# A change to a kernel

A Trainium2 kernel in raw Bass. Each change is traced through the code before it is run; then its result is given, and at the end why.

## The kernel

This version passes the check below. Parts that the changes do not touch are left out, as marked.

~~~python
from contextlib import ExitStack
import concourse.bass as bass
from concourse import mybir
F32 = mybir.dt.float32
I32 = mybir.dt.int32
ALU = mybir.AluOpType
ACT = mybir.ActivationFunctionType
AX_X = mybir.AxisListType.X
P = 128
UNROLL = 5
# ... lines 11 to 35 stand in the diff
    x_rows = x.rearrange("(p j) d -> p j d", j=J)
    out_rows = out.rearrange("(p j) d -> p j d", j=J)
    table_rows = table.rearrange("(p j) d -> p j d", j=J)
    with ExitStack() as ctx:
        def sb(name, shape, dt=F32):
            return ctx.enter_context(nc.sbuf_tensor(name, shape, dt))
        def ps(name, shape):
            return ctx.enter_context(nc.psum_tensor(name, shape, F32))
# ... lines 44 to 50 stand in the diff
        w_upd2_sb = sb("w_upd2_sb", [D, D])
        b_msg1_bc = sb("b_msg1_bc", [P, D])
        b_upd2_bc = sb("b_upd2_bc", [P, D])
        b_msg2_col = sb("b_msg2_col", [D, 1])
        b_upd1_col = sb("b_upd1_col", [D, 1])
        b_msg2_rep = sb("b_msg2_rep", [D, P])
        w_both = sb("w_both", [D, D])
# ... lines 58 to 99 stand in the diff
        dst_loaded = sem("dst_loaded")
        cols_loaded = sem("cols_loaded")
        x_loaded = [sem(f"x_loaded{k}") for k in range(UNROLL)]
        consts_made = sem("consts_made")
        iota_made = sem("iota_made")
        iota_moved = sem("iota_moved")
        prod_ready = sem("prod_ready")
        b_rep_made = sem("b_rep_made")
        both_made = sem("both_made")
        dve_step = sem("dve_step")
        bounds_made = sem("bounds_made")
        ranges_stored = sem("ranges_stored")
        base_loaded = sem("base_loaded")
# ... lines 113 to 119 left out
        h_made = sem("h_made")
        h_turned = sem("h_turned")
        h_t_made = sem("h_t_made")
        table_ready = sem("table_ready")
        update_ready = sem("update_ready")
        table_made = sem("table_made")
        update_made = sem("update_made")
        table_stored = [sem(f"table_stored{k}") for k in range(UNROLL)]
        pool_turns = sem("pool_turns")
        act_turns = sem("act_turns")
        index_loaded = [sem(f"index_loaded{k}") for k in range(UNROLL)]
        attr_loaded = [sem(f"attr_loaded{k}") for k in range(UNROLL)]
        gathered = [sem(f"gathered{k}") for k in range(UNROLL)]
        pre_ready = sem("pre_ready")
        summed = sem("summed")
        relued = sem("relued")
        masks_made = sem("masks_made")
        seg_ready = sem("seg_ready")
        accumulated = sem("accumulated")
        rel_made = sem("rel_made")
        wide_masks = sem("wide_masks")
        wide_ready = sem("wide_ready")
# ... lines 142 to 147 stand in the diff
        u_added = sem("u_added")
        u_relued = sem("u_relued")
# ... lines 150 to 156 stand in the diff
        block = ctx.enter_context(nc.Block())
        @block.sync
        def _(sp):
# ... lines 160 to 165 stand in the diff
            with sp.Fori(1, GBODIES) as i:
# ... lines 167 to 190 stand in the diff
                for k in range(UNROLL):
                    sp.wait_ge(out_stored[k], i * 16)
                    load_res(i, k)
        @block.gpsimd
        def _(pool):
            pool.memset(identity[:, :], 1.0).then_inc(pool_turns, 1)
            pool.wait_ge(pool_turns, 1)
# ... lines 198 to 211 stand in the diff
                for k in range(UNROLL):
                    pool.wait_ge(index_loaded[k], i * 16 + 16)
                    pool.sem_inc(pool_turns, 1)
                    for t in range(TILES):
                        pool.indirect_dma_start(rows[:, k, t, :], None, table,
                                                bass.IndirectOffsetOnAxis(index[:, k, t:t + 1], 0))\
                            .then_inc(gathered[k], 16)
            with pool.Fori(0, GBODIES) as i:
                for k in range(UNROLL):
                    pool.wait_ge(res_loaded[k], i * 16 + 16)
                    pool.tensor_tensor(x_res[:, k], x_res[:, k],
                                       b_upd2_bc[0:NP, :].unsqueeze(1).to_broadcast([NP, ROWS, D]), ALU.add)\
                        .then_inc(res_biased, 1)
        @block.tensor
        def _(pe):
# ... lines 227 to 245 stand in the diff
                for k in range(UNROLL):
                    if not last or k + 1 < UNROLL:
                        turn_h(i * UNROLL + (k + 1), (k + 1) % UNROLL)
                    node_products(i * UNROLL + k, k)
            turn_h(0, 0)
            with pe.Fori(0, GBODIES - 1) as i:
# ... lines 252 to 311 stand in the diff
                last.then_inc(o_ready, 1)
            def out_groups(i, last):
                for k in range(UNROLL):
                    if not last or k + 2 < UNROLL:
                        update_products(i * UNROLL + (k + 2), (k + 2) % UNROLL)
                    out_products(i * UNROLL + k, k)
            pe.wait_ge(edges_done, 1)
            update_products(0, 0)
            update_products(1, 1)
            with pe.Fori(0, GBODIES - 1) as i:
                out_groups(i, False)
            out_groups(GBODIES - 1, True)
        @block.scalar
        def _(act):
            for tile, source in W_LOADS:
                act.dma_start(tile, source).then_inc(w_loaded, 16)
            for credited in (h_made, u_relued, update_made, update_ready, h_turned, seg_ready, o_ready):
                act.sem_inc(credited, CREDIT)
            act.wait_ge(w_loaded, 16 * len(W_LOADS))
            act.wait_ge(consts_made, 2)
            def deviation(i):
                act.wait_ge(stats_made, i + 1)
                act.sem_inc(act_turns, 1)
                j = i * BLOCK
# ... lines 336 to 342 stand in the diff
                    last = act.activation(h[:, k, r, :], x_all[:, bass.ds(j, 1), :].rearrange("p a d -> p (a d)"),
# ... lines 344 to 350 stand in the diff
                               bias=b_upd1_col[:, :]).then_inc(update_made, 1)
            def node_groups(i, last):
                for k in range(UNROLL):
                    if not last or k + 2 < UNROLL:
                        if k + 2 == UNROLL:
                            act.wait_ge(scales_made, i + 2)
                            act.sem_inc(act_turns, 1)
                        normalise(i * UNROLL + (k + 2), (k + 2) % UNROLL)
                    if not last and k == 1:
                        deviation(i + 1)
                    update_out(i * UNROLL + k, k)
            deviation(0)
            act.wait_ge(scales_made, 1)
            normalise(0, 0)
            normalise(1, 1)
# ... lines 366 to 380 stand in the diff
                    if not last or k + 1 < UNROLL:
                        relu_u(i * UNROLL + (k + 1), (k + 1) % UNROLL)
                    store(i * UNROLL + k, k)
            relu_u(0, 0)
            with act.Fori(0, GBODIES - 1) as i:
                out_groups(i, False)
            out_groups(GBODIES - 1, True)
            for k in range(UNROLL):
                act.wait_ge(out_stored[k], 16 * GBODIES)
        @block.vector
# ... lines 391 to 396 stand in the diff
            dve.tensor_reduce(bounds[:, 1, :], dst_chunks, AX_X, ALU.max).then_inc(dve_step, 1)
            dve.wait_ge(bounds_made, 1)
            dve.wait_ge(dve_step, 1)
            dve.tensor_tensor(bounds[:, 2, :], bounds[:, 1, :], bounds[:, 0, :], ALU.subtract).then_inc(bounds_made, 1)
            def statistics(i, k):
                dve.wait_ge(x_loaded[k], i * 16 + 16)
                for r in range(ROWS):
                    j = (i * UNROLL + k) * ROWS + r
                    last = dve.bn_stats(stats[:, k * ROWS + r, :],
                                        x_all[:, bass.ds(j, 1), :].rearrange("p a d -> p (a d)"))
                last.then_inc(stats_taken, 1)
            def join_statistics(i):
                dve.wait_ge(stats_taken, i * UNROLL + UNROLL)
                _, mean_e, squares_e, _, mean_o, squares_o = (stats[:, :, q] for q in range(6))
                dve.tensor_tensor(mean_sum[:, :], mean_e, mean_o, ALU.add).then_inc(halves_joined, 1)
                dve.tensor_tensor(mean_gap[:, :], mean_e, mean_o, ALU.subtract).then_inc(halves_joined, 1)
                dve.tensor_tensor(squares[:, :], squares_e, squares_o, ALU.add).then_inc(halves_joined, 1)
                dve.wait_ge(halves_joined, i * 4 + 3)
                dve.tensor_tensor(mean_gap[:, :], mean_gap[:, :], mean_gap[:, :], ALU.mult).then_inc(halves_joined, 1)
                dve.wait_ge(halves_joined, i * 4 + 4)
                dve.scalar_tensor_tensor(squares[:, :], mean_gap[:, :], D / 4.0, squares[:, :], ALU.mult, ALU.add)\
                    .then_inc(stats_made, 1)
            def scales(i):
                dve.wait_ge(deviation_made, i + 1)
                block = rstd[:, bass.ds(i * BLOCK, BLOCK)]
                dve.reciprocal(block, block).then_inc(rstd_made, 1)
                dve.wait_ge(rstd_made, i + 1)
# ... lines 424 to 431 stand in the diff
                    dve.wait_ge(table_stored[k], i * 16)
                dve.wait_ge(table_ready, i * UNROLL + (k + 1))
                dve.tensor_tensor(table_out[:, k], seg[0:NP, k % 2, :].rearrange("p (r d) -> p r d", r=ROWS),
                                  b_msg1_bc[0:NP, :].unsqueeze(1).to_broadcast([NP, ROWS, D]), ALU.add)\
                    .then_inc(table_made, 1)
            def node_groups(i, first, last):
                between = {0: (0, 1, 2), 1: (3, 4)}
                for k in range(UNROLL):
                    if not last or k + 1 < UNROLL:
                        h_t_out(i * UNROLL + (k + 1), (k + 1) % UNROLL)
                    if not last:
                        for s in between.get(k, ()):
# ... lines 444 to 446 left out
                        if k == 2:
                            scales(i + 1)
                    table_rows_out(i, k, first)
            for k in range(UNROLL):
                statistics(0, k)
            join_statistics(0)
            scales(0)
            dve.wait_ge(w_loaded, 16 * len(W_LOADS))
            h_t_out(0, 0)
            node_groups(0, True, False)
            with dve.Fori(1, GBODIES - 1) as i:
                node_groups(i, False, False)
# ... lines 459 to 545 stand in the diff
            def out_groups(i, last):
                for k in range(UNROLL):
                    if not last or k + 1 < UNROLL:
                        add_update(i * UNROLL + (k + 1), (k + 1) % UNROLL)
                    add_residual(i * UNROLL + k, k)
            add_update(0, 0)
            with dve.Fori(0, GBODIES - 1) as i:
                out_groups(i, False)
            out_groups(GBODIES - 1, True)
def kernel(x, src, dst, edge_attr_64, L0_gnn_msg_w1, L0_gnn_msg_b1, L0_gnn_msg_w2, L0_gnn_msg_b2, L0_gnn_upd_w1,
           L0_gnn_upd_b1, L0_gnn_upd_w2, L0_gnn_upd_b2):
    import numpy as np
    import concourse.bacc as bacc
    from concourse.bass_utils import run_bass_kernel_spmd
    x, src, dst, attr = (np.asarray(a) for a in (x, src, dst, edge_attr_64))
# ... lines 561 to 563 left out
    e, k_attr = attr.shape
    chunks = e // CHUNK
    arrays = {
        "x": x,
        "src": src.reshape(chunks, TILES, P).transpose(0, 2, 1),
        "dst_rows": dst.reshape(chunks // UNROLL, UNROLL, CHUNK),
        "dst_cols": dst.reshape(chunks, TILES, P).transpose(2, 0, 1),
        "attr": attr.reshape(chunks, CHUNK, k_attr).transpose(0, 2, 1),
        "w_src": w1[:d], "w_attr": w1[d:], "b_msg1": b1.reshape(1, d), "w_msg2_t": w2.T, "b_msg2": b2.reshape(d, 1),
# ... lines 573 to 581 left out
~~~

## The check

Each version is built for the chip and then run in the instruction-level simulator with its race detector on. The run must end, and the outputs must be finite and agree with the reference within bounds. A version can fail by a data race, a semaphore race, a deadlock, NaN or inf, wrong values, a read of memory that it has not written, or a refusal by the build. The simulator fills memory that was never written with NaN and refuses most reads of bytes that still belong to an earlier tile.

## Change 1, to the kernel above

~~~diff
--- before.py
+++ after.py
@@ -11,25 +11,29 @@
 TILES = 5
 CHUNK = TILES * P
 WINDOW = 128
-WIDE = 512
+WIDE = 256
+EARLY = 15
 ROWS = 4
 EPS = 1e-5
-BACK = [1, 3, 2, 2, 2]
-CREDIT = 5
+BACK = [1, 2, 2, 2, 2]
+BACK_SIX = [2, 2, 2, 2, 2, 2]
+CREDIT = 6
+def after(step, back=0):
+    return step + (CREDIT + 1 - back)
 def gnn_layer(nc, x, src, dst_rows, dst_cols, attr, w_src, w_attr, b_msg1, w_msg2_t, b_msg2, w_node, w_agg, b_upd1,
               w_upd2, b_upd2, out):
     N, D = x.shape
     CHUNKS, K_ATTR, _ = attr.shape
-    BODIES = CHUNKS // UNROLL
+    BODIES = (CHUNKS - EARLY) // UNROLL
     NP = N // (ROWS * UNROLL * 5)
     J = N // NP
     GROUPS = J // ROWS
     GBODIES = GROUPS // UNROLL
     BLOCK = UNROLL * ROWS
     WINDOWS = -(-N // WIDE)
-    PADDED = WINDOWS * WIDE
+    PADDED = max(WINDOWS + 1, J * D // WIDE) * WIDE
     CP = dst_rows.shape[0]
-    assert D == P and CHUNKS % UNROLL == 0 and GROUPS % UNROLL == 0 and NP <= P and NP * J == N
+    assert D == P and CHUNKS % UNROLL == 0 and EARLY % UNROLL == 0 and EARLY < BODIES and GROUPS % UNROLL == 0 and NP <= P and NP * J == N
     assert N - 1 + WINDOW <= PADDED and J * D <= PADDED and CP * UNROLL == CHUNKS
     table = nc.dram_tensor("table", (N, D), F32, kind="Internal").ap()
     ranges = nc.dram_tensor("ranges", (2, CHUNKS), F32, kind="Internal").ap()
@@ -44,7 +48,7 @@
         def sem(name):
             return ctx.enter_context(nc.semaphore(name))
         w_src_sb = sb("w_src_sb", [D, D])
-        w_attr_sb = sb("w_attr_sb", [K_ATTR, D])
+        w_attr_sb = sb("w_attr_sb", [2 * K_ATTR, D])
         w_msg2_t_sb = sb("w_msg2_t_sb", [D, D])
         w_node_sb = sb("w_node_sb", [D, D])
         w_agg_sb = sb("w_agg_sb", [D, D])
@@ -58,42 +62,55 @@
         bias_both = sb("bias_both", [P, D])
         identity = sb("identity", [P, P])
         eps = sb("eps", [P, 1])
-        iota_sb = sb("iota_sb", [P, WIDE])
         sums = sb("sums", [P, PADDED])
         update = sb("update", [P, PADDED])
         x_all = sums[0:NP, 0:J * D].rearrange("p (j d) -> p j d", d=D)
-        dst_sb = sb("dst_sb", [P, CHUNKS, TILES], I32)
         dst_rel = sb("dst_rel", [P, CHUNKS, TILES])
+        dst_sb = dst_rel[:, :, :].bitcast(I32)
         bounds = sb("bounds", [CP, 3, UNROLL])
         base_bc = sb("base_bc", [P, CHUNKS])
-        span_row = sb("span_row", [1, CHUNKS])
-        base_row = sb("base_row", [1, CHUNKS], I32)
         span_max = sb("span_max", [1, 1])
         span_int = sb("span_int", [1, 1], I32)
         rel = sb("rel", [P, TILES])
         index = sb("index", [P, UNROLL, TILES], I32)
         rows = sb("rows", [P, UNROLL, TILES, D])
-        attrs = sb("attrs", [K_ATTR, UNROLL, CHUNK])
+        attr_space = sb("attr_space", [2 * K_ATTR, UNROLL * CHUNK])
+        attrs = attr_space[0:K_ATTR, :].rearrange("f (k e) -> f k e", k=UNROLL)
+        attrs_early = attr_space[K_ATTR:2 * K_ATTR, 0:CHUNK]
+        span_row = attr_space[K_ATTR:K_ATTR + 1, CHUNK:CHUNK + CHUNKS]
+        base_row = attr_space[K_ATTR:K_ATTR + 1, CHUNK + CHUNKS:CHUNK + 2 * CHUNKS].bitcast(I32)
         hidden = sb("hidden", [P, UNROLL, TILES * D])
-        masks = sb("masks", [P, TILES * WIDE])
-        mask = masks[:, 0:2 * TILES * WINDOW].rearrange("p (k t w) -> p k t w", k=2, t=TILES)
-        mask_wide = masks[:, :].rearrange("p (t w) -> p t w", t=TILES)
+        space = sb("space", [P, UNROLL * ROWS * D])
+        mask = space[:, 0:2 * TILES * WINDOW].rearrange("p (k t w) -> p k t w", k=2, t=TILES)
+        mask_wide = space[:, 0:TILES * WIDE].rearrange("p (t w) -> p t w", t=TILES)
+        h_early_t = space[:, 2 * CHUNK:3 * CHUNK]
+        h_early = space[:, 3 * CHUNK:4 * CHUNK].rearrange("p (t d) -> p t d", t=TILES)
         dst_chunks = hidden[0:CP].rearrange("p k f -> p (k f)").bitcast(I32).rearrange("p (k f) -> p k f", k=UNROLL)
+        index_early = sb("index_early", [P, EARLY, TILES], I32)
+        early = sb("early", [P, EARLY, TILES, D])
+        stats_early = sb("stats_early", [P, TILES, 6])
+        sum_early = sb("sum_early", [P, TILES])
+        gap_early = sb("gap_early", [P, TILES])
+        squares_early = sb("squares_early", [P, TILES])
+        rstd_early = sb("rstd_early", [P, TILES])
+        shift_early = sb("shift_early", [P, TILES])
         stats = sb("stats", [NP, BLOCK, 6])
         mean_sum = sb("mean_sum", [NP, BLOCK])
         mean_gap = sb("mean_gap", [NP, BLOCK])
         squares = sb("squares", [NP, BLOCK])
-        rstd = sb("rstd", [NP, J])
-        shift = sb("shift", [NP, J])
-        table_out = sb("table_out", [NP, UNROLL, ROWS, D])
-        x_res = table_out
+        rstd = attr_space[0:NP, CHUNK + 2 * CHUNKS:CHUNK + 2 * CHUNKS + J]
+        shift = attr_space[0:NP, CHUNK + 2 * CHUNKS + J:CHUNK + 2 * CHUNKS + 2 * J]
+        table_out = space[0:NP, :].rearrange("p (k r d) -> p k r d", k=UNROLL, r=ROWS)
+        iota_sb = space[:, 0:WIDE]
+        x_res = early[0:NP, 0:UNROLL, 0:ROWS, :]
         h = rows[0:NP, :, 0:ROWS, :]
         h_t = hidden[:, :, 0:ROWS * NP]
         u = h_t
         pre = ps("pre", [P, 2, 1024])
         seg = ps("seg", [P, 2, 512])
-        iota_ps = ps("iota_ps", [P, WIDE])
-        setup_ps = ps("setup_ps", [P, 2, P])
+        iota_ps = ps("iota_ps", [P, 512])
+        spare = ps("spare", [P, 512])
+        iota = iota_ps[:, 0:WIDE]
         bank = [pre[:, 0, 0:512], pre[:, 0, 512:1024], pre[:, 1, 0:512], pre[:, 1, 512:1024], iota_ps[:, :]]
         bank = [b[:, 0:ROWS * NP] for b in bank]
         w_loaded = sem("w_loaded")
@@ -142,6 +159,18 @@
         wide_added = sem("wide_added")
         sums_cleared = sem("sums_cleared")
         edges_done = sem("edges_done")
+        index_early_loaded = sem("index_early_loaded")
+        gathered_early = sem("gathered_early")
+        attr_early_loaded = sem("attr_early_loaded")
+        early_stats = sem("early_stats")
+        early_joined = sem("early_joined")
+        early_squares = sem("early_squares")
+        early_deviation = sem("early_deviation")
+        early_rstd = sem("early_rstd")
+        early_scales = sem("early_scales")
+        early_normal = sem("early_normal")
+        early_turned = sem("early_turned")
+        early_moved = sem("early_moved")
         res_loaded = [sem(f"res_loaded{k}") for k in range(UNROLL)]
         res_biased = sem("res_biased")
         u_ready = sem("u_ready")
@@ -150,7 +179,7 @@
         o_ready = sem("o_ready")
         o_made = sem("o_made")
         out_stored = [sem(f"out_stored{k}") for k in range(UNROLL)]
-        W_LOADS = [(w_src_sb[:, :], w_src), (w_attr_sb[:, :], w_attr), (w_msg2_t_sb[:, :], w_msg2_t),
+        W_LOADS = [(w_src_sb[:, :], w_src), (w_attr_sb[0:K_ATTR, :], w_attr), (w_attr_sb[K_ATTR:, :], w_attr), (w_msg2_t_sb[:, :], w_msg2_t),
                    (w_node_sb[:, :], w_node), (w_agg_sb[:, :], w_agg), (w_upd2_sb[:, :], w_upd2),
                    (b_msg1_bc[:, :], b_msg1.to_broadcast([P, D])), (b_upd2_bc[:, :], b_upd2.to_broadcast([P, D])),
                    (b_msg2_col[:, :], b_msg2), (b_upd1_col[:, :], b_upd1)]
@@ -160,6 +189,7 @@
             def load_x(i, k):
                 j = (i * UNROLL + k) * ROWS
                 sp.dma_start(x_all[:, bass.ds(j, ROWS), :], x_rows[:, bass.ds(j, ROWS), :]).then_inc(x_loaded[k], 16)
+            sp.dma_start(index_early[:, :, :], src[0:EARLY].rearrange("c p t -> p c t")).then_inc(index_early_loaded, 16)
             sp.dma_start(dst_chunks, dst_rows).then_inc(dst_loaded, 16)
             for k in range(UNROLL):
                 load_x(0, k)
@@ -167,24 +197,36 @@
                 for k in range(UNROLL):
                     sp.wait_ge(x_loaded[k], i * 16)
                     load_x(i, k)
-            sp.dma_start(dst_sb[:, :, :], dst_cols).then_inc(cols_loaded, 16)
+            sp.dma_start(dst_sb, dst_cols).then_inc(cols_loaded, 16)
             sp.wait_ge(bounds_made, 2)
             sp.dma_start(ranges[0].rearrange("(p k) -> p k", k=UNROLL), bounds[:, 0, :]).then_inc(ranges_stored, 16)
             sp.dma_start(ranges[1].rearrange("(p k) -> p k", k=UNROLL), bounds[:, 2, :]).then_inc(ranges_stored, 16)
             sp.wait_ge(ranges_stored, 32)
             sp.dma_start(base_bc[:, :], ranges[0:1, :].to_broadcast([P, CHUNKS])).then_inc(base_loaded, 16)
-            sp.dma_start(span_row[:, :], ranges[1:2, :]).then_inc(base_loaded, 16)
-            with sp.Fori(0, BODIES) as i:
-                for k in range(UNROLL):
-                    c = i * UNROLL + k
-                    sp.wait_ge(summed, c + 1)
+            sp.dma_start(span_row, ranges[1:2, :]).then_inc(base_loaded, 16)
+            with sp.Fori(0, GBODIES) as i:
+                for k in range(UNROLL):
+                    g = i * UNROLL + k
+                    sp.wait_ge(table_made, after(g))
+                    sp.dma_start(table_rows[:, bass.ds(g * ROWS, ROWS), :], table_out[:, k]).then_inc(table_stored[k], 16)
+            def load_chunks(i, n, steps):
+                for k in range(UNROLL):
+                    c = i * UNROLL + (k + EARLY)
+                    sp.wait_ge(summed, after(n + k, steps))
                     sp.dma_start(index[:, k, :], src[bass.ds(c, 1)].rearrange("a p t -> p (a t)"))\
                         .then_inc(index_loaded[k], 16)
                     sp.dma_start(attrs[:, k, :], attr[bass.ds(c, 1)].rearrange("a f e -> f (a e)"))\
                         .then_inc(attr_loaded[k], 16)
+            with sp.Fori(0, EARLY) as i:
+                load_chunks(i, i * (UNROLL + 1), UNROLL + 1)
+                sp.wait_ge(summed, after(i * (UNROLL + 1), 1))
+                sp.dma_start(attrs_early, attr[bass.ds(i, 1)].rearrange("a f e -> f (a e)")).then_inc(attr_early_loaded, 16)
+            with sp.Fori(EARLY, BODIES) as i:
+                load_chunks(i, i * UNROLL + EARLY, UNROLL)
             def load_res(i, k):
                 j = (i * UNROLL + k) * ROWS
                 sp.dma_start(x_res[:, k], x_rows[:, bass.ds(j, ROWS), :]).then_inc(res_loaded[k], 16)
+            sp.wait_ge(early_normal, EARLY)
             for k in range(UNROLL):
                 load_res(0, k)
             with sp.Fori(1, GBODIES) as i:
@@ -198,14 +240,13 @@
             pool.affine_select(out=identity[:, :], in_=identity[:, :], compare_op=ALU.is_equal, fill=0.0, base=0,
                                pattern=[[-1, P]], channel_multiplier=1).then_inc(consts_made, 1)
             pool.memset(eps[:, :], EPS).then_inc(consts_made, 1)
-            pool.iota(iota_sb[:, :], pattern=[[1, WIDE]], base=0, channel_multiplier=0,
+            pool.iota(iota_sb, pattern=[[1, WIDE]], base=0, channel_multiplier=0,
                       allow_small_or_imprecise_dtypes=True).then_inc(iota_made, 1)
-            with pool.Fori(0, GBODIES) as i:
-                for k in range(UNROLL):
-                    g = i * UNROLL + k
-                    pool.wait_ge(table_made, g + CREDIT + 1)
-                    pool.sem_inc(pool_turns, 1)
-                    pool.dma_start(table_rows[:, bass.ds(g * ROWS, ROWS), :], table_out[:, k]).then_inc(table_stored[k], 16)
+            pool.wait_ge(index_early_loaded, 16)
+            for c in range(EARLY):
+                for t in range(TILES):
+                    pool.indirect_dma_start(early[:, c, t, :], None, x, bass.IndirectOffsetOnAxis(index_early[:, c, t:t + 1], 0))\
+                        .then_inc(gathered_early, 16)
             for k in range(UNROLL):
                 pool.wait_ge(table_stored[k], 16 * GBODIES)
             with pool.Fori(0, BODIES) as i:
@@ -227,19 +268,19 @@
             pe.wait_ge(w_loaded, 16 * len(W_LOADS))
             pe.wait_ge(consts_made, 2)
             def turn_h(g, k):
-                pe.wait_ge(h_made, g + CREDIT + 1)
-                pe.wait_ge(h_t_made, g + CREDIT + 1 - BACK[k])
+                pe.wait_ge(h_made, after(g))
+                pe.wait_ge(h_t_made, after(g, BACK[k]))
                 for r in range(ROWS):
                     last = pe.transpose(pre[:, k % 2, r * NP:(r + 1) * NP], h[:, k, r, :], identity[0:NP, 0:NP])
                 last.then_inc(h_turned, 1)
             def node_products(g, k):
-                pe.wait_ge(h_t_made, g + CREDIT + 1)
-                pe.wait_ge(table_made, g + CREDIT + 1 - BACK[k])
+                pe.wait_ge(h_t_made, after(g))
+                pe.wait_ge(table_made, after(g, BACK[k]))
                 for r in range(ROWS):
                     last = pe.matmul(seg[0:NP, k % 2, r * D:(r + 1) * D], h_t[:, k, r * NP:(r + 1) * NP],
                                      w_src_sb[:, :], start=True, stop=True)
                 last.then_inc(table_ready, 1)
-                pe.wait_ge(update_made, g + CREDIT + 1 - BACK[k])
+                pe.wait_ge(update_made, after(g, BACK[k]))
                 pe.matmul(pre[:, k % 2, 512:512 + ROWS * NP], w_node_sb[:, :], h_t[:, k, :],
                           start=True, stop=True).then_inc(update_ready, 1)
             def node_groups(i, last):
@@ -252,60 +293,94 @@
                 node_groups(i, False)
             node_groups(GBODIES - 1, True)
             pe.wait_ge(b_rep_made, 1)
-            pe.matmul(setup_ps[:, 0, :], w_msg2_t_sb[:, :], w_agg_sb[:, :], start=True, stop=True)
-            pe.matmul(setup_ps[:, 1, :], b_msg2_rep[:, :], w_agg_sb[:, :], start=True, stop=True).then_inc(prod_ready, 1)
-            def attr_products(i, k):
+            pe.matmul(spare[:, 0:D], w_msg2_t_sb[:, :], w_agg_sb[:, :], start=True, stop=True)
+            pe.matmul(spare[:, D:2 * D], b_msg2_rep[:, :], w_agg_sb[:, :], start=True, stop=True).then_inc(prod_ready, 1)
+            def attr_products(i, n, k, back):
                 pe.wait_ge(attr_loaded[k], i * 16 + 16)
-                pe.wait_ge(summed, i * UNROLL + (k + CREDIT + 1 - BACK[k]))
+                pe.wait_ge(summed, after(n + k, back[k]))
                 for t in range(TILES):
-                    last = pe.matmul(pre[:, k % 2, t * D:(t + 1) * D], attrs[:, k, t * P:(t + 1) * P], w_attr_sb[:, :],
-                                     start=True, stop=True)
+                    last = pe.matmul(pre[:, k % 2, t * D:(t + 1) * D], attrs[:, k, t * P:(t + 1) * P],
+                                     w_attr_sb[0:K_ATTR, :], start=True, stop=True)
                 last.then_inc(pre_ready, 1)
-            def segment_sums(i, k):
-                pe.wait_ge(masks_made, i * UNROLL + (k + 1))
-                pe.wait_ge(accumulated, i * UNROLL + (k + CREDIT + 1 - BACK[k]))
+            def early_products(i, n):
+                pe.wait_ge(attr_early_loaded, i * 16 + 16)
+                pe.wait_ge(early_moved, i * 2 + 2)
+                pe.wait_ge(summed, after(n + UNROLL, 2))
+                for t in range(TILES):
+                    pe.matmul(pre[:, UNROLL % 2, t * D:(t + 1) * D], attrs_early[:, t * P:(t + 1) * P],
+                              w_attr_sb[K_ATTR:, :], start=True, stop=False)
+                    last = pe.matmul(pre[:, UNROLL % 2, t * D:(t + 1) * D], h_early_t[:, t * P:(t + 1) * P],
+                                     w_src_sb[:, :], start=False, stop=True)
+                last.then_inc(pre_ready, 1)
+            def turn_early(i, k):
+                if k == 2:
+                    pe.wait_ge(early_normal, i + 1)
+                    for t in range(TILES - 1):
+                        last = pe.transpose(spare[:, t * P:(t + 1) * P], h_early[:, t, :], identity[:, :])
+                    last.then_inc(early_turned, 1)
+                if k == 3:
+                    pe.wait_ge(early_moved, i * 2 + 1)
+                    pe.transpose(spare[:, 0:P], h_early[:, TILES - 1, :], identity[:, :]).then_inc(early_turned, 1)
+            def hidden_slot(k):
+                return k if k < UNROLL else 2
+            def segment_sums(n, k, back):
+                pe.wait_ge(masks_made, n + (k + 1))
+                pe.wait_ge(accumulated, after(n + k, back[k]))
                 for t in range(TILES):
                     pe.matmul(seg[:, k % 2, WINDOW:2 * WINDOW], bias_both[:, :], mask[:, k % 2, t, :],
                               start=(t == 0), stop=(t == TILES - 1))
-                pe.wait_ge(relued, i * UNROLL + (k + 1))
+                pe.wait_ge(relued, n + (k + 1))
                 for t in range(TILES):
-                    last = pe.matmul(seg[:, k % 2, 0:WINDOW], hidden[:, k, t * D:(t + 1) * D], mask[:, k % 2, t, :],
-                                     start=(t == 0), stop=(t == TILES - 1))
+                    last = pe.matmul(seg[:, k % 2, 0:WINDOW], hidden[:, hidden_slot(k), t * D:(t + 1) * D],
+                                     mask[:, k % 2, t, :], start=(t == 0), stop=(t == TILES - 1))
                 last.then_inc(seg_ready, 1)
-            def wide_sums(i, k, w):
-                pe.wait_ge(relued, i * UNROLL + (k + 1))
-                pe.wait_ge(wide_masks, (i * UNROLL + k) * WINDOWS + w + 1)
-                for t in range(TILES):
-                    pe.matmul(seg[:, 0, :], hidden[:, k, t * D:(t + 1) * D], mask_wide[:, t, :], start=(t == 0), stop=(t == TILES - 1))
-                for t in range(TILES):
-                    last = pe.matmul(seg[:, 1, :], bias_both[:, :], mask_wide[:, t, :],
-                                     start=(t == 0), stop=(t == TILES - 1))
-                last.then_inc(wide_ready, 1)
+            def wide_sums(n, k):
+                with pe.Fori(0, WINDOWS) as w:
+                    pe.wait_ge(relued, n + (k + 1))
+                    pe.wait_ge(wide_masks, (n + k) * WINDOWS + w + 1)
+                    for t in range(TILES):
+                        pe.matmul(seg[:, 0, 0:WIDE], hidden[:, hidden_slot(k), t * D:(t + 1) * D], mask_wide[:, t, :],
+                                  start=(t == 0), stop=(t == TILES - 1))
+                    for t in range(TILES):
+                        last = pe.matmul(seg[:, 1, 0:WIDE], bias_both[:, :], mask_wide[:, t, :],
+                                         start=(t == 0), stop=(t == TILES - 1))
+                    last.then_inc(wide_ready, 1)
+            def edge_steps(i, n, steps, wide):
+                back = BACK if steps == UNROLL else BACK_SIX
+                for k in range(steps):
+                    if k < UNROLL:
+                        attr_products(i, n, k, back)
+                    else:
+                        early_products(i, n)
+                    if wide:
+                        wide_sums(n, k)
+                    elif k > 0:
+                        segment_sums(n, k - 1, back)
+                    if steps > UNROLL:
+                        turn_early(i, k)
+                if not wide:
+                    segment_sums(n, steps - 1, back)
+            def edge_loops(wide):
+                with pe.Fori(0, EARLY) as i:
+                    edge_steps(i, i * (UNROLL + 1), UNROLL + 1, wide)
+                with pe.Fori(EARLY, BODIES) as i:
+                    edge_steps(i, i * UNROLL + EARLY, UNROLL, wide)
             pe.wait_ge(both_made, 2)
-            pe.wait_ge(update_made, GROUPS + CREDIT)
+            pe.wait_ge(update_made, after(GROUPS - 1))
             pe.wait_ge(span_known, 1)
             span = pe.value_load(span_int[0:1, 0:1], min_val=0, max_val=N)
             with pe.If(span < WINDOW):
-                with pe.Fori(0, BODIES) as i:
-                    for k in range(UNROLL):
-                        attr_products(i, k)
-                        if k > 0:
-                            segment_sums(i, k - 1)
-                    segment_sums(i, UNROLL - 1)
+                edge_loops(wide=False)
             with pe.Else():
-                with pe.Fori(0, BODIES) as i:
-                    for k in range(UNROLL):
-                        attr_products(i, k)
-                        with pe.Fori(0, WINDOWS) as w:
-                            wide_sums(i, k, w)
+                edge_loops(wide=True)
             def update_products(g, k):
-                pe.wait_ge(u_added, g + 1)
+                pe.wait_ge(u_added, after(g, UNROLL))
                 pe.matmul(bank[k], w_both[:, :],
                           sums[:, 0:N].rearrange("f (p j) -> f j p", j=J)[:, bass.ds(g * ROWS, ROWS), :],
                           start=True, stop=True).then_inc(u_ready, 1)
             def out_products(g, k):
-                pe.wait_ge(u_relued, g + CREDIT + 1)
-                pe.wait_ge(o_made, g + CREDIT + 1 - BACK[k])
+                pe.wait_ge(u_relued, after(g))
+                pe.wait_ge(o_made, after(g, BACK[k]))
                 for r in range(ROWS):
                     last = pe.matmul(seg[0:NP, k % 2, r * D:(r + 1) * D], u[:, k, r * NP:(r + 1) * NP], w_upd2_sb[:, :],
                                      start=True, stop=True)
@@ -336,7 +411,7 @@
                 act.activation(rstd[:, bass.ds(j, BLOCK)], squares[:, :], ACT.Sqrt,
                                scale=1.0 / D, bias=eps[0:NP, :]).then_inc(deviation_made, 1)
             def normalise(g, k):
-                act.wait_ge(h_turned, g + 1)
+                act.wait_ge(h_turned, after(g, UNROLL))
                 act.sem_inc(act_turns, 1)
                 for r in range(ROWS):
                     j = g * ROWS + r
@@ -344,7 +419,7 @@
                                           ACT.Relu, scale=rstd[:, bass.ds(j, 1)], bias=shift[:, bass.ds(j, 1)])
                 last.then_inc(h_made, 1)
             def update_out(g, k):
-                act.wait_ge(update_ready, g + CREDIT + 1)
+                act.wait_ge(update_ready, after(g))
                 act.sem_inc(act_turns, 1)
                 act.activation(update[:, 0:N].rearrange("f (p j) -> f j p", j=J)[:, bass.ds(g * ROWS, ROWS), :],
                                pre[:, k % 2, 512:512 + ROWS * NP].rearrange("f (r p) -> f r p", r=ROWS), ACT.Identity,
@@ -366,15 +441,34 @@
             with act.Fori(0, GBODIES - 1) as i:
                 node_groups(i, False)
             node_groups(GBODIES - 1, True)
-            with act.Fori(0, BODIES) as i:
-                for k in range(UNROLL):
-                    act.wait_ge(summed, i * UNROLL + (k + CREDIT + 1))
-                    act.activation(hidden[:, k, :], hidden[:, k, :], ACT.Relu).then_inc(relued, 1)
+            def relu_hidden(n, k):
+                slot = k if k < UNROLL else 2
+                act.wait_ge(summed, after(n + k))
+                act.activation(hidden[:, slot, :], hidden[:, slot, :], ACT.Relu).then_inc(relued, 1)
+            def early_h(i, k):
+                if k == 0:
+                    act.wait_ge(early_squares, i + 1)
+                    act.activation(rstd_early[:, :], squares_early[:, :], ACT.Sqrt, scale=1.0 / D, bias=eps[:, :])\
+                        .then_inc(early_deviation, 1)
+                if k == 1:
+                    act.wait_ge(early_scales, i + 1)
+                    act.sem_inc(act_turns, 1)
+                    for t in range(TILES):
+                        last = act.activation(h_early[:, t, :], early[:, bass.ds(i, 1), t, :].rearrange("p a d -> p (a d)"),
+                                              ACT.Relu, scale=rstd_early[:, t:t + 1], bias=shift_early[:, t:t + 1])
+                    last.then_inc(early_normal, 1)
+            with act.Fori(0, EARLY) as i:
+                for k in range(UNROLL + 1):
+                    relu_hidden(i * (UNROLL + 1), k)
+                    early_h(i, k)
+            with act.Fori(EARLY, BODIES) as i:
+                for k in range(UNROLL):
+                    relu_hidden(i * UNROLL + EARLY, k)
             def store(g, k):
-                act.wait_ge(o_made, g + CREDIT + 1)
+                act.wait_ge(o_made, after(g))
                 act.dma_start(out_rows[:, bass.ds(g * ROWS, ROWS), :], x_res[:, k]).then_inc(out_stored[k], 16)
             def relu_u(g, k):
-                act.wait_ge(u_added, g + CREDIT + 1)
+                act.wait_ge(u_added, after(g))
                 act.activation(u[:, k], u[:, k], ACT.Relu).then_inc(u_relued, 1)
             def out_groups(i, last):
                 for k in range(UNROLL):
@@ -391,6 +485,8 @@
         def _(dve):
             for credited in (summed, accumulated, h_t_made, table_made, u_added, o_made):
                 dve.sem_inc(credited, CREDIT)
+            dve.wait_ge(iota_made, 1)
+            dve.tensor_copy(iota, iota_sb).then_inc(iota_moved, 1)
             dve.memset(update[:, N:PADDED], 0.0)
             dve.wait_ge(dst_loaded, 16)
             dve.tensor_reduce(bounds[:, 0, :], dst_chunks, AX_X, ALU.min).then_inc(bounds_made, 1)
@@ -424,8 +520,8 @@
                 dve.scalar_tensor_tensor(shift[:, bass.ds(i * BLOCK, BLOCK)], mean_sum[:, :], -0.5, block,
                                          ALU.mult, ALU.mult).then_inc(scales_made, 1)
             def h_t_out(g, k):
-                dve.wait_ge(h_turned, g + CREDIT + 1)
-                dve.wait_ge(update_ready, g + 1)
+                dve.wait_ge(h_turned, after(g))
+                dve.wait_ge(update_ready, after(g, UNROLL))
                 dve.tensor_copy(h_t[:, k, :], pre[:, k % 2, 0:ROWS * NP]).then_inc(h_t_made, 1)
             def table_rows_out(i, k, first):
                 if not first:
@@ -459,87 +555,131 @@
             node_groups(GBODIES - 1, False, True)
             dve.tensor_copy(b_msg2_rep[:, :], b_msg2_col[:, 0:1].to_broadcast([D, P])).then_inc(b_rep_made, 1)
             dve.wait_ge(base_loaded, 32)
-            dve.tensor_copy(base_row[:, :], base_bc[0:1, :]).then_inc(dve_step, 1)
-            dve.tensor_reduce(span_max[:, :], span_row[:, :], AX_X, ALU.max).then_inc(dve_step, 1)
+            dve.tensor_copy(base_row, base_bc[K_ATTR:K_ATTR + 1, :]).then_inc(dve_step, 1)
+            dve.tensor_reduce(span_max[:, :], span_row, AX_X, ALU.max).then_inc(dve_step, 1)
             dve.wait_ge(dve_step, 3)
             dve.tensor_copy(span_int[:, :], span_max[:, :]).then_inc(span_known, 1)
-            dve.wait_ge(h_made, GROUPS + CREDIT)
+            dve.wait_ge(h_made, after(GROUPS - 1))
             dve.memset(sums[:, :], 0.0).then_inc(sums_cleared, 1)
             dve.wait_ge(cols_loaded, 16)
-            dve.tensor_tensor(dst_rel[:, :, :], dst_sb[:, :, :],
+            dve.tensor_tensor(dst_rel[:, :, :], dst_sb,
                               base_bc[:, :].unsqueeze(2).to_broadcast([P, CHUNKS, TILES]), ALU.subtract)\
                 .then_inc(dve_step, 1)
-            def sum_rows(i, k):
-                dve.wait_ge(gathered[k], i * (16 * TILES) + 16 * TILES)
-                dve.wait_ge(pre_ready, i * UNROLL + (k + 1))
-                dve.tensor_tensor(hidden[:, k, :], pre[:, k % 2, 0:TILES * D],
-                                  rows[:, k].rearrange("p t d -> p (t d)"), ALU.add).then_inc(summed, 1)
-            def make_masks(i, k):
-                dve.wait_ge(seg_ready, i * UNROLL + (k + CREDIT + 1 - BACK[k]))
-                c = i * UNROLL + k
-                dve.tensor_tensor(mask[:, k % 2], iota_ps[:, 0:WINDOW].unsqueeze(1).to_broadcast([P, TILES, WINDOW]),
+            def sum_rows(i, n, k):
+                dve.wait_ge(pre_ready, n + (k + 1))
+                if k < UNROLL:
+                    dve.wait_ge(gathered[k], i * (16 * TILES) + 16 * TILES)
+                    dve.tensor_tensor(hidden[:, k, :], pre[:, k % 2, 0:TILES * D],
+                                      rows[:, k].rearrange("p t d -> p (t d)"), ALU.add).then_inc(summed, 1)
+                else:
+                    dve.tensor_tensor(hidden[:, 2, :].rearrange("p (t d) -> p t d", t=TILES),
+                                      pre[:, k % 2, 0:TILES * D].rearrange("p (t d) -> p t d", t=TILES),
+                                      b_msg1_bc[:, :].unsqueeze(1).to_broadcast([P, TILES, D]), ALU.add)\
+                        .then_inc(summed, 1)
+            def early_rows(i, k):
+                if k == 0:
+                    for t in range(TILES):
+                        last = dve.bn_stats(stats_early[:, t, :], early[:, bass.ds(i, 1), t, :].rearrange("p a d -> p (a d)"))
+                    last.then_inc(early_stats, 1)
+                    dve.wait_ge(early_stats, i + 1)
+                    _, mean_e, squares_e, _, mean_o, squares_o = (stats_early[:, :, q] for q in range(6))
+                    dve.tensor_tensor(sum_early[:, :], mean_e, mean_o, ALU.add).then_inc(early_joined, 1)
+                    dve.tensor_tensor(gap_early[:, :], mean_e, mean_o, ALU.subtract).then_inc(early_joined, 1)
+                    dve.tensor_tensor(squares_early[:, :], squares_e, squares_o, ALU.add).then_inc(early_joined, 1)
+                    dve.wait_ge(early_joined, i * 4 + 3)
+                    dve.tensor_tensor(gap_early[:, :], gap_early[:, :], gap_early[:, :], ALU.mult).then_inc(early_joined, 1)
+                    dve.wait_ge(early_joined, i * 4 + 4)
+                    dve.scalar_tensor_tensor(squares_early[:, :], gap_early[:, :], D / 4.0, squares_early[:, :],
+                                             ALU.mult, ALU.add).then_inc(early_squares, 1)
+                if k == 1:
+                    dve.wait_ge(early_deviation, i + 1)
+                    dve.reciprocal(rstd_early[:, :], rstd_early[:, :]).then_inc(early_rstd, 1)
+                    dve.wait_ge(early_rstd, i + 1)
+                    dve.scalar_tensor_tensor(shift_early[:, :], sum_early[:, :], -0.5, rstd_early[:, :],
+                                             ALU.mult, ALU.mult).then_inc(early_scales, 1)
+                if k == 3:
+                    dve.wait_ge(early_turned, i * 2 + 1)
+                    dve.tensor_copy(h_early_t[:, 0:(TILES - 1) * P], spare[:, 0:(TILES - 1) * P]).then_inc(early_moved, 1)
+                if k == 4:
+                    dve.wait_ge(early_turned, i * 2 + 2)
+                    dve.tensor_copy(h_early_t[:, (TILES - 1) * P:TILES * P], spare[:, 0:P]).then_inc(early_moved, 1)
+            def make_masks(c, n, k, back):
+                dve.wait_ge(seg_ready, after(n + k, back[k]))
+                dve.tensor_tensor(mask[:, k % 2], iota[:, 0:WINDOW].unsqueeze(1).to_broadcast([P, TILES, WINDOW]),
                                   dst_rel[:, bass.ds(c, 1), :].rearrange("p a t -> p (a t)").unsqueeze(2)
                                   .to_broadcast([P, TILES, WINDOW]), ALU.is_equal).then_inc(masks_made, 1)
-            def accumulate(i, k):
-                base = dve.value_load(base_row[0:1, bass.ds(i * UNROLL + k, 1)], min_val=0, max_val=N - 1)
-                dve.wait_ge(seg_ready, i * UNROLL + (k + CREDIT + 1))
-                dve.wait_ge(accumulated, i * UNROLL + (k + CREDIT))
+            def accumulate(c, n, k):
+                base = dve.value_load(base_row[0:1, bass.ds(c, 1)], min_val=0, max_val=N - 1)
+                dve.wait_ge(seg_ready, after(n + k))
+                dve.wait_ge(accumulated, after(n + k, 1))
                 for total, part in ((sums, 0), (update, WINDOW)):
                     columns = total[:, bass.ds(base, WINDOW)]
                     last = dve.tensor_tensor(columns, seg[:, k % 2, part:part + WINDOW], columns, ALU.add)
                 last.then_inc(accumulated, 1)
-            def accumulate_wide(n, w):
-                dve.wait_ge(wide_ready, n + 1)
-                for total, part in ((sums, 0), (update, 1)):
-                    columns = total[:, bass.ds(w * WIDE, WIDE)]
-                    last = dve.tensor_tensor(columns, seg[:, part, :], columns, ALU.add)
-                last.then_inc(wide_added, 1)
+            def accumulate_wide(c, n, k):
+                dve.tensor_scalar(rel[:, :], dst_rel[:, bass.ds(c, 1), :].rearrange("p a t -> p (a t)"),
+                                  base_bc[:, bass.ds(c, 1)], None, ALU.add).then_inc(rel_made, 1)
+                with dve.Fori(0, WINDOWS) as w:
+                    m = (n + k) * WINDOWS + w
+                    dve.wait_ge(rel_made, m + n + (k + 1))
+                    dve.tensor_tensor(mask_wide, iota.unsqueeze(1).to_broadcast([P, TILES, WIDE]),
+                                      rel[:, :].unsqueeze(2).to_broadcast([P, TILES, WIDE]), ALU.is_equal)\
+                        .then_inc(wide_masks, 1)
+                    dve.wait_ge(wide_masks, m + 1)
+                    dve.tensor_scalar(rel[:, :], rel[:, :], -float(WIDE), None, ALU.add).then_inc(rel_made, 1)
+                    dve.wait_ge(wide_ready, m + 1)
+                    for total, part in ((sums, 0), (update, 1)):
+                        columns = total[:, bass.ds(w * WIDE, WIDE)]
+                        last = dve.tensor_tensor(columns, seg[:, part, 0:WIDE], columns, ALU.add)
+                    last.then_inc(wide_added, 1)
+                    dve.wait_ge(wide_added, m + 1)
+            def edge_steps(i, n, steps, wide):
+                back = BACK if steps == UNROLL else BACK_SIX
+                def chunk(k):
+                    return i * UNROLL + (k + EARLY) if k < UNROLL else i
+                for k in range(steps):
+                    if not wide:
+                        make_masks(chunk(k), n, k, back)
+                    sum_rows(i, n, k)
+                    if steps > UNROLL:
+                        early_rows(i, k)
+                    if wide:
+                        accumulate_wide(chunk(k), n, k)
+                    elif k > 0:
+                        accumulate(chunk(k - 1), n, k - 1)
+                if not wide:
+                    accumulate(chunk(steps - 1), n, steps - 1)
+            def edge_loops(wide):
+                with dve.Fori(0, EARLY) as i:
+                    edge_steps(i, i * (UNROLL + 1), UNROLL + 1, wide)
+                with dve.Fori(EARLY, BODIES) as i:
+                    edge_steps(i, i * UNROLL + EARLY, UNROLL, wide)
             dve.wait_ge(prod_ready, 1)
-            dve.tensor_copy(w_both[:, :], setup_ps[:, 0, :]).then_inc(both_made, 1)
-            dve.tensor_copy(bias_both[:, :], setup_ps[:, 1, :]).then_inc(both_made, 1)
-            dve.wait_ge(update_made, GROUPS + CREDIT)
-            dve.wait_ge(iota_made, 1)
-            dve.tensor_copy(iota_ps[:, :], iota_sb[:, :]).then_inc(iota_moved, 1)
+            dve.tensor_copy(w_both[:, :], spare[:, 0:D]).then_inc(both_made, 1)
+            dve.tensor_copy(bias_both[:, :], spare[:, D:2 * D]).then_inc(both_made, 1)
+            dve.wait_ge(update_made, after(GROUPS - 1))
             dve.wait_ge(span_known, 1)
             dve.wait_ge(sums_cleared, 1)
             dve.wait_ge(iota_moved, 1)
             dve.wait_ge(dve_step, 4)
+            for k in range(UNROLL):
+                dve.wait_ge(table_stored[k], 16 * GBODIES)
+            dve.wait_ge(gathered_early, 16 * EARLY * TILES)
             span = dve.value_load(span_int[0:1, 0:1], min_val=0, max_val=N)
             with dve.If(span < WINDOW):
-                with dve.Fori(0, BODIES) as i:
-                    for k in range(UNROLL):
-                        make_masks(i, k)
-                        sum_rows(i, k)
-                        if k > 0:
-                            accumulate(i, k - 1)
-                    accumulate(i, UNROLL - 1)
+                edge_loops(wide=False)
             with dve.Else():
-                with dve.Fori(0, BODIES) as i:
-                    for k in range(UNROLL):
-                        sum_rows(i, k)
-                        c = i * UNROLL + k
-                        dve.tensor_copy(rel[:, :], dst_sb[:, bass.ds(c, 1), :].rearrange("p a t -> p (a t)"))\
-                            .then_inc(rel_made, 1)
-                        with dve.Fori(0, WINDOWS) as w:
-                            n = c * WINDOWS + w
-                            dve.wait_ge(rel_made, n + c + 1)
-                            dve.tensor_tensor(mask_wide, iota_ps[:, :].unsqueeze(1).to_broadcast([P, TILES, WIDE]),
-                                              rel[:, :].unsqueeze(2).to_broadcast([P, TILES, WIDE]), ALU.is_equal)\
-                                .then_inc(wide_masks, 1)
-                            dve.wait_ge(wide_masks, n + 1)
-                            dve.tensor_scalar(rel[:, :], rel[:, :], -float(WIDE), None, ALU.add).then_inc(rel_made, 1)
-                            accumulate_wide(n, w)
-                            dve.wait_ge(wide_added, n + 1)
+                edge_loops(wide=True)
             dve.drain().then_inc(edges_done, 1)
             def add_update(g, k):
                 dve.wait_ge(u_ready, g + 1)
-                dve.wait_ge(o_ready, g + 1)
+                dve.wait_ge(o_ready, after(g, UNROLL))
                 dve.tensor_tensor(u[:, k].rearrange("f (r p) -> f r p", r=ROWS),
                                   bank[k].rearrange("f (r p) -> f r p", r=ROWS),
                                   update[:, 0:N].rearrange("f (p j) -> f j p", j=J)[:, bass.ds(g * ROWS, ROWS), :],
                                   ALU.add).then_inc(u_added, 1)
             def add_residual(g, k):
-                dve.wait_ge(o_ready, g + CREDIT + 1)
+                dve.wait_ge(o_ready, after(g))
                 dve.wait_ge(res_biased, g + 1)
                 dve.tensor_tensor(x_res[:, k], seg[0:NP, k % 2, :].rearrange("p (r d) -> p r d", r=ROWS),
                                   x_res[:, k], ALU.add).then_inc(o_made, 1)
~~~

### Trace

1. Hunks in order:
- Constants: `WIDE` 256, `EARLY` 15, `BACK[1]` 3 to 2, `BACK_SIX`, `CREDIT` 6, `after()`, and new `BODIES` and `PADDED`.
- SBUF: `dst_sb`, `iota_sb`, `table_out`, `rstd`, `shift`, `span_row`, `base_row`, `x_res` become views; `early` and its statistics are new.
- PSUM: `iota_ps` and `spare` take a bank each.
- Twelve semaphores, and a second `w_attr` load.
- SP: early index load, table stores, chunk loads with an early attr load.
- Pool: early gathers from `x`; its table stores leave.
- PE, ACT, DVE: bodies of six steps, then of five.

2. Sizes. N is not printed. The old asserts need `J * D` = 12800 <= `PADDED`, `N - 1 + WINDOW <= PADDED` and NP <= 128, so N is about 12300 to 12600; take N=12500: NP=125, J=100, GROUPS=25, GBODIES=5. New WINDOWS=49 and PADDED=max(50, 50)*256=12800; N-1+128=12627 fits. `CP` <= 128 bounds CHUNKS at 640, and 625 is taken as the demanding case.

3. Does SBUF hold it? Bytes per partition: `sums` and `update` 102400; `dst_rel` 12500; `base_bc` 2500; `early` 38400; `rows`, `attr_space`, `hidden` 38400; `space` 10240; twelve 512-byte constants 6144. That is 210584. Small ones: `stats` 480, three of 80, `index_early` 300, `index` 100, early statistics 220, others about 100, giving 212024. Rounding each to 32 bytes adds about 360. The Trainium skill's SBUF page gives about 208 KiB usable. It fits by about 450 bytes; CHUNKS=640 would add 360 more and still fit. PSUM is 4+2+1+1 = 8 banks, exactly full.

4. `attr_space`, 3200 words. Is any view overwritten early? `attrs` is partitions 0..63 (K_ATTR taken as 64); `attrs_early` partitions 64..127, columns 0..639; `span_row` 640..1264 and `base_row` 1265..1889 on partition 64; `rstd` and `shift` 1890..2089 on 0..124. Only `attrs` meets `rstd`/`shift`. SP issues attr loads after `sp.wait_ge(table_made, after(24))`. The last table row follows `h_t_made`, `h_turned`, `h_made`, hence the last ACT read of the scales. Closed.

5. `space`, 2560 words. Pool writes `iota_sb`; DVE waits `iota_made` and copies to PSUM before any table row. `table_out` then fills it, stored by SP. DVE waits all five `table_stored[k]` at 80 before the edge loops, so masks (0..1279) and `h_early_t` (1280..1919) follow the stores. ACT writes `h_early` (1920..2559) behind `early_scales`, incremented inside that loop. Does the SP move create a cycle? SP first needs `bounds_made`, produced by DVE before the node phase. It does not.

6. `dst_sb` on `dst_rel`: the subtraction is elementwise over the same four bytes, with `cols_loaded` before and `dve_step` 4 before the readers. The wide path recovers destinations by adding `base_bc[:, c]`. `base_row` is copied partition 64 to 64, a quadrant start, and `dve_step` 3 is awaited before use.

7. Credits. Every credited wait whose step back is unchanged moved by one: `h_turned` at g+1 with credit 5 is `after(g, UNROLL)` = g+2 with credit 6, likewise `update_ready`, `u_added`, `o_ready`. `table_ready`, `masks_made`, `relued` carry no credit and keep plain counts. `BACK[1]`=2 is stricter: turn_h(6) needs h_t_made of group 4, which node_products(4), already issued, required. No cycle there; out_products(6) needs o_made of 4, already needed by out_products(5).

8. Parity over the loop change. In six-step bodies same parity is two steps back always. The five-step body begins at n=15*5+15=90, equal to 15*6. Its k=0 follows k=5 (parity 1) and back 1 is more than enough; k=1 needs step 89, given by back 2. Chunks: early 0..14, regular i*5+k+15, the last 121*5+19=624. All are covered once.

9. SP loads. In body i slot k waits for step 6i+k-6, its former reader. At i=15 it waits for step 85+k, past the former reader 84+k. `attrs_early` waits for step 6i-1, the previous early sum, which follows PE's read through `pre_ready`. Each DMA semaphore has one load in flight; `gathered_early` has 75 at once but is only awaited at its full 1200.

10. Six-step handshake, i=0. DVE k=0: sum 0, statistics, `early_squares` 1. ACT: relu 0, Sqrt, `early_deviation` 1. DVE k=1: sum 1, reciprocal, `early_scales` 1, then accumulate 0, which PE serves after attr products 1. ACT: relu 1, normalise. PE k=2: products 2, segment 1, four transposes, `early_turned` 1. DVE k=3: sum 3, copy, `early_moved` 1. PE k=3: segment 2, then waits for 1, fifth transpose, `early_turned` 2. DVE k=4: copy, `early_moved` 2. PE k=5 waits for 2. Nothing waits on a later item of its own dependency. For i=7 the values are 15 and 16; for i=14, 29 and 30, single producer each. In the wide path each `wide_sums(k)` is served by `accumulate_wide(k)` before the next early wait, so the order also proceeds.

11. Are early buffers reused safely? `spare` is rewritten at k=3 only after `early_moved` 2i+1, and in the next body after early_products waited for 2i+2; before the loops PE waits `both_made` 2. `h_early_t` is rewritten after DVE waited on `pre_ready` of step 5. `hidden[:, 2]` at step 5: make_masks(5) waited for seg_ready of step 3, so step 2's reader ended. `squares_early` is rewritten after `early_deviation`; `rstd_early` and `shift_early` after the transposes that follow `early_normal`.

12. Is the two-matmul group sound? For each t, attr uses start=True and h uses start=False in the same columns, then the next t starts. The Trainium skill's PSUM page says a `first_mm` clears bits and not data, so finished columns survive. Operands both start at partition 64, and the second `w_attr` load fills those rows. Values: relu of normalised x by `w_src`, plus attr, plus `b_msg1_bc`, equals table row plus attr.

13. `x_res` now lies in `early`. `sp.wait_ge(early_normal, EARLY)` precedes load_res; ACT's last read has then completed, and the DVE statistics came earlier in that chain. Closed by that line.

14. Weighing: no fault was met. The riskiest accesses are `x_res` over `early`, closed by the `early_normal` wait, and `attrs` over `rstd`, closed by SP's last `table_made` wait. What remains is the thin SBUF margin and unprinted sizes. The forecast is a pass.

Verdict before the run: it passes the check (chance of passing: 82 in 100).

### Result

The version passed the check.

## Why change 1 passed

A near version failed with a data race:

~~~text
RaceCondition: Single-core race (core 0)
WRITE(space) without proper synchronization with prior op READ(space) which is PE instruction #9673, but this WRITE is only synchronized with PE instructions through #9657. The current op is SDMA packets on HWDGE queue of SP (qSPDynamicHW) engines 0,1,2,3,4 (#1292 on engine 0).
Prior Instruction I-1275 :  PE Matmult wait:S[relued]>=R[PE_tmp_1265] out=[dt.float32@seg_set:[[1024, 128], [1, 128]]] in=[dt.float32@space_set:[[2560, 128], [1, 128]], dt.float32@hidden_set+2560:[[3200, 128], [1, 128]]] start_tensor_calc=True stop_tensor_calc=False tile_size=(128, 128) tile_position=(0, 0) 
[cut]
~~~

From that version to this one:

~~~diff
--- before.py
+++ after.py
@@ -103,5 +103,5 @@
         table_out = space[0:NP, :].rearrange("p (k r d) -> p k r d", k=UNROLL, r=ROWS)
         iota_sb = space[:, 0:WIDE]
-        x_res = table_out
+        x_res = early[0:NP, 0:UNROLL, 0:ROWS, :]
         h = rows[0:NP, :, 0:ROWS, :]
         h_t = hidden[:, :, 0:ROWS * NP]
@@ -227,4 +227,5 @@
                 j = (i * UNROLL + k) * ROWS
                 sp.dma_start(x_res[:, k], x_rows[:, bass.ds(j, ROWS), :]).then_inc(res_loaded[k], 16)
+            sp.wait_ge(early_normal, EARLY)
             for k in range(UNROLL):
                 load_res(0, k)
~~~

The easiest break was the residual load after the edge loops. SP's last loop wait is `sp.wait_ge(summed, after(n + k, steps))`. With 625 steps, as the trace assumes, it covers the sum of step 619 only, while PE may still have to read the masks of steps 618 to 624 in `space`.

In the near version `x_res = table_out` put that load into `space`. The message names an SP-queue DMA write against a PE read of `space`. The `hidden_set+2560` operand is slot 4 (4 × 640), and offset 0 of `space` is the even mask at t=0. This is likely segment_sums for k=4 of the last body but one, step 619: after the last matmul of attr_products for that step come ten matmuls of segment_sums for step 618, five bias matmuls and then this one, which is the distance of 16 from #9657 to #9673. Its mask words 0 to 639 overlap `x_res[:, 0]`, words 0 to 511.

`x_res = early[0:NP, 0:UNROLL, 0:ROWS, :]` removes the overlap, because the edge loops last read `early` in body 14. `sp.wait_ge(early_normal, EARLY)` states that order directly: `early_normal` follows ACT's reads, and through `early_scales` and `early_squares` also the `bn_stats` reads. SP's later `summed` waits already imply it, so that wait alone, with the old address, would leave the mask race (not run).

The rule comes from the message: a DMA write must be ordered after every earlier reader of its bytes.

On a chip. No chip run of this version is shown, and a pass in the simulator leaves that open.

The trace in hindsight. The forecast was right. Step 13 decided it: the moved `x_res` and the wait that orders its load. It did not ask why `x_res` had left `table_out`, which now lies in `space`, where the mask reads outlast SP's last wait.

Step 9 is false in "Each DMA semaphore has one load in flight": `base_loaded` has two, awaited at 32, `ranges_stored` two, each `gathered[k]` five per body, and `w_loaded` eleven, all awaited in full.

Steps 2, 3 and 8 rest on assumed sizes and step 4 on an assumed K_ATTR. The message's engines 0 to 4 fit 125 partitions by the Trainium skill's DMA page (5 is the largest divisor up to 16), which supports NP=125. The pass settles the SBUF margin and the build's acceptance of the views; CHUNKS stays unprinted.

To carry over. When a DMA target is aliased onto a buffer used by a previous loop, find the last reader on every engine and compare it with the last step that the issuing queue has waited for. A wait on a related event does not cover a reader that comes later.
